# A change to a kernel

A Trainium2 kernel in Tile for eight cores. Each change is traced through the code before it is run; then its result is given, and at the end why.

## The inputs

From the reference program:

~~~python
kernel_name = 'mk_flamingo_gated_d1_seqx_r8_6c934b'
~~~

The reference program's inputs, by name, type and shape, before any split over the cores:

~~~text
x: bfloat16 [16, 128, 256]
ctx_2048: bfloat16 [16, 128, 256]
mask_Bx1x2048_fk1: bfloat16 [16, 1, 256]
g_xattn: bfloat16 [1]
g_ffn: bfloat16 [1]
L0_xattn_Wq: bfloat16 [128, 128]
L0_xattn_bq: bfloat16 [128]
L0_xattn_Wk: bfloat16 [128, 128]
L0_xattn_bk: bfloat16 [128]
L0_xattn_Wv: bfloat16 [128, 128]
L0_xattn_bv: bfloat16 [128]
L0_ffn_W_gate: bfloat16 [16, 256]
L0_ffn_W_qkv: bfloat16 [768, 256]
~~~

## The kernel

This version passes the check below.

~~~python
import math
from concourse import mybir
from concourse.masks import make_identity
F32 = mybir.dt.float32
BF16 = mybir.dt.bfloat16
U32 = mybir.dt.uint32
ALU = mybir.AluOpType
ACTF = mybir.ActivationFunctionType
AX = mybir.AxisListType
ENG = mybir.EngineType
CORES = ("core_a", "core_b", "hbm")
def input_shard_spec():
    return {
        "x": (CORES, None, None),
        "ctx_2048": (CORES, None, None),
        "mask_Bx1x2048_fk1": (CORES, None, None),
    }
def kernel(tc, ins, outs):
    nc = tc.nc
    out = outs[0]
    x, ctx, msk = ins["x"], ins["ctx_2048"], ins["mask_Bx1x2048_fk1"]
    with (
        tc.sbuf_pool(name="const", bufs=1) as cp,
        tc.sbuf_pool(name="work", bufs=2) as wp,
        tc.sbuf_pool(name="probs", bufs=4) as pp,
        tc.psum_pool(name="ps_s", bufs=2) as ps_s,
        tc.psum_pool(name="ps_o", bufs=2) as ps_o,
        tc.psum_pool(name="ps_m", bufs=2) as ps_m,
    ):
        sched = tc.manual_schedule(engines={ENG.PE, ENG.Activation, ENG.DVE, ENG.Pool, ENG.SP})
        sched.__enter__()
        x_sb = cp.tile([128, 2, 256], BF16, name="x_sb")
        c_sb = cp.tile([128, 2, 256], BF16, name="c_sb")
        w3 = cp.tile([128, 3, 128], BF16, name="w3")
        wqkv = cp.tile([128, 6, 256], BF16, name="wqkv")
        wg = cp.tile([16, 256], BF16, name="wg")
        bvrow = cp.tile([1, 128], BF16, name="bvrow")
        cbf = cp.tile([128, 8], BF16, name="cbf")
        ident = cp.tile([128, 128], BF16, name="ident")
        def col(ap):
            return ap.rearrange("(p a) -> p a", a=1)
        with nc.allow_non_contiguous_dma(reason="columns"):
            nc.sync.dma_start(out=x_sb[:, 0, :], in_=x[0])
            nc.scalar.dma_start(out=w3[:, 1, :], in_=ins["L0_xattn_Wk"][:, :])
            nc.scalar.dma_start(out=c_sb[:, 0, :], in_=ctx[0])
            nc.sync.dma_start(out=w3[:, 0, :], in_=ins["L0_xattn_Wq"][:, :])
            nc.sync.dma_start(out=cbf[:, 0:1], in_=col(ins["L0_xattn_bk"][:]))
            nc.sync.dma_start(out=cbf[:, 1:2], in_=col(ins["L0_xattn_bq"][:]))
            nc.scalar.preload_act_table_set("natural_log_exp_and_others")
            nc.sync.dma_start(out=w3[:, 2, :], in_=ins["L0_xattn_Wv"][:, :])
            nc.sync.dma_start(out=cbf[:, 2:6], in_=msk[:, :, :].rearrange("b a (s p) -> p (b a s)", p=128))
            nc.sync.dma_start(out=bvrow[0:1], in_=ins["L0_xattn_bv"][:].rearrange("(a f) -> a f", a=1))
            nc.sync.dma_start(out=c_sb[:, 1, :], in_=ctx[1])
            nc.sync.dma_start(out=x_sb[:, 1, :], in_=x[1])
            nc.sync.dma_start(out=cbf[:, 6:7], in_=col(ins["g_xattn"][:]).to_broadcast([128, 1]))
            nc.sync.dma_start(out=cbf[:, 7:8], in_=col(ins["g_ffn"][:]).to_broadcast([128, 1]))
            nc.sync.dma_start(out=wqkv[:], in_=ins["L0_ffn_W_qkv"][:, :].rearrange("(i p) c -> p i c", p=128))
            nc.sync.dma_start(out=wg[:], in_=ins["L0_ffn_W_gate"][:, :])
        make_identity(nc, ident[:])
        ones = cp.tile([1, 128], BF16, name="ones")
        nc.vector.memset(ones[:], 1.0)
        eps = cp.tile([128, 1], F32, name="eps")
        nc.vector.memset(eps[:], 1e-5)
        half = cp.tile([128, 1], F32, name="half")
        nc.vector.memset(half[:], -0.5)
        mcol = cp.tile([128, 1], BF16, name="mcol")
        nc.vector.memset(mcol[:], 1.0 / 256)
        def band(name, width, n):
            groups = 128 // (width * n)
            sel = cp.tile([128, n, groups], F32, name=name + "_s")
            nc.gpsimd.memset(sel[:], 1.0)
            for base, cm in ((0, 1), (width - 1, -1)):
                nc.gpsimd.affine_select(
                    out=sel[:], in_=sel[:], compare_op=ALU.is_ge, fill=0.0, base=base,
                    pattern=[[-width * cm, n], [-width * n * cm, groups]], channel_multiplier=cm,
                )
            m = cp.tile([128, n], F32, name=name)
            nc.vector.tensor_reduce(out=m[:], in_=sel[:], axis=AX.X, op=ALU.add)
            return m
        jmask = band("jmask", 8, 4)
        vmask = band("vmask", 16, 2)
        neg = cp.tile([128, 128], BF16, name="neg")
        nc.gpsimd.memset(neg[:], 0.0)
        nc.gpsimd.affine_select(
            out=neg[:], in_=neg[:], compare_op=ALU.is_ge, fill=-1.0e30, base=0,
            pattern=[[1, 128]], channel_multiplier=-1,
        )
        iota16 = cp.tile([128, 16], F32, name="iota16")
        nc.gpsimd.iota(iota16[:], pattern=[[1, 16]], base=0, channel_multiplier=0,
                       allow_small_or_imprecise_dtypes=True)
        vsh = [cp.tile([128, 17], BF16, name=f"vsh{b}") for b in range(2)]
        for b in range(2):
            nc.gpsimd.memset(vsh[b][:], 1.0)
        xn = cp.tile([128, 2, 256], BF16, name="xn")
        q_sb = cp.tile([128, 2, 256], BF16, name="q_sb")
        km = cp.tile([128, 4, 2, 256], BF16, name="km")
        vT = cp.tile([128, 2, 2, 16, 9], BF16, name="vT")
        w3T = cp.tile([128, 3, 128], BF16, name="w3T")
        cols = cp.tile([128, 8], F32, name="cols")
        kbias = cp.tile([128, 4], F32, name="kbias")
        gt = cp.tile([128, 2], F32, name="gt")
        tmg = cp.tile([128, 4], F32, name="tmg")
        xt_in = cp.tile([128, 2, 2, 128], BF16, name="xt_in")
        def bn(b):
            st = cp.tile([128, 6], F32, name=f"st{b}")
            mv = cp.tile([128, 2], F32, name=f"mv{b}")
            nc.vector.bn_stats(out=st[:], in_=x_sb[:, b, :])
            nc.vector.bn_aggr(out=mv[:], in_=st[:])
            return mv
        def normed(b, mv, rs):
            nc.vector.tensor_scalar(out=xn[:, b, :], in0=x_sb[:, b, :], scalar1=mv[:, 0:1], scalar2=rs[:],
                                    op0=ALU.subtract, op1=ALU.mult)
        mv0 = bn(0)
        ln0 = cp.tile([128, 1], F32, name="ln0")
        rs0 = cp.tile([128, 1], F32, name="rs0")
        nc.scalar.activation(out=ln0[:], in_=mv0[:, 1:2], func=ACTF.Ln, bias=eps[:])
        nc.scalar.activation(out=rs0[:], in_=ln0[:], func=ACTF.Exp, scale=-0.5)
        pw = ps_m.tile([128, 3, 128], BF16, tag="m", name="pw")
        nc.tensor.transpose(pw[:, 1, :], w3[:, 1, :], ident[:])
        nc.vector.tensor_copy(w3T[:, 1, :], pw[:, 1, :])
        nc.tensor.transpose(pw[:, 0, :], w3[:, 0, :], ident[:])
        nc.vector.tensor_copy(w3T[:, 0, :], pw[:, 0, :])
        pk0 = ps_o.tile([128, 256], F32, tag="o", name="pk0")
        nc.tensor.matmul(pk0[:], lhsT=w3T[:, 1, :], rhs=c_sb[:, 0, :], start=True, stop=True)
        normed(0, mv0, rs0)
        nc.vector.tensor_copy(cols[:, 0:2], cbf[:, 0:2])
        nc.vector.tensor_scalar(out=kbias[:], in0=jmask[:], scalar1=cols[:, 0:1], scalar2=None, op0=ALU.mult)
        pq0 = ps_o.tile([128, 256], F32, tag="o", name="pq0")
        nc.tensor.matmul(pq0[:], lhsT=w3T[:, 0, :], rhs=xn[:, 0, :], start=True, stop=True)
        nc.vector.tensor_scalar(out=km[:, 0, 0, :], in0=pk0[:], scalar1=cols[:, 0:1], scalar2=jmask[:, 0:1],
                                op0=ALU.add, op1=ALU.mult)
        nc.vector.tensor_scalar(out=q_sb[:, 0, :], in0=pq0[:], scalar1=cols[:, 1:2], scalar2=None, op0=ALU.add)
        for j in range(1, 4):
            nc.scalar.activation(out=km[:, j, 0, :], in_=pk0[:], func=ACTF.Identity, bias=kbias[:, j : j + 1],
                                 scale=jmask[:, j : j + 1])
        def v_weights():
            nc.tensor.transpose(pw[:, 2, :], w3[:, 2, :], ident[:])
            nc.vector.tensor_copy(w3T[:, 2, :], pw[:, 2, :])
            nc.vector.tensor_copy(cols[:, 2:8], cbf[:, 2:8])
        def v_project(b):
            pv = ps_m.tile([128, 2, 128], F32, tag="m", name="pv")
            for s in range(2):
                nc.tensor.matmul(pv[:, s, :], lhsT=c_sb[:, b, 128 * s : 128 * s + 128], rhs=w3T[:, 2, :],
                                 start=True, stop=False)
                nc.tensor.matmul(pv[:, s, :], lhsT=ones[0:1, 0:128], rhs=bvrow[0:1, :], start=False, stop=True)
            for s in range(2):
                mc = cols[:, 2 + 2 * b + s : 3 + 2 * b + s]
                nc.vector.tensor_scalar(out=vT[:, b, s, :, 0:8], in0=pv[:, s, :].rearrange("p (h d) -> p h d", d=8),
                                        scalar1=mc, scalar2=None, op0=ALU.mult)
                nc.gpsimd.tensor_copy(vT[:, b, s, :, 8], mc.to_broadcast([128, 16]))
        def gates():
            nc.scalar.activation(out=gt[:], in_=cols[:, 6:8], func=ACTF.Exp, scale=2.0)
            nc.vector.tensor_scalar(out=gt[:], in0=gt[:], scalar1=1.0, scalar2=None, op0=ALU.add)
            nc.vector.reciprocal(gt[:], gt[:])
            nc.vector.tensor_scalar(out=gt[:], in0=gt[:], scalar1=-2.0, scalar2=1.0, op0=ALU.mult, op1=ALU.add)
            nc.vector.tensor_scalar(out=tmg[:], in0=cols[:, 2:6], scalar1=gt[:, 0:1], scalar2=None, op0=ALU.mult)
        rs1 = cp.tile([128, 1], F32, name="rs1")
        def norm1():
            mv1 = bn(1)
            ve = cp.tile([128, 1], F32, name="ve")
            nc.vector.tensor_scalar(out=ve[:], in0=mv1[:, 1:2], scalar1=1e-5, scalar2=None, op0=ALU.add)
            nc.gpsimd.tensor_tensor(out=rs1[:], in0=ve[:], in1=half[:], op=ALU.pow)
            return mv1
        def qk1(mv1):
            normed(1, mv1, rs1)
            pk = ps_m.tile([128, 256], F32, tag="m", name="pk1")
            nc.tensor.matmul(pk[:], lhsT=w3T[:, 1, :], rhs=c_sb[:, 1, :], start=True, stop=True)
            pq = ps_m.tile([128, 256], F32, tag="m", name="pq1")
            nc.tensor.matmul(pq[:], lhsT=w3T[:, 0, :], rhs=xn[:, 1, :], start=True, stop=True)
            for j in range(4):
                nc.vector.tensor_scalar(out=km[:, j, 1, :], in0=pk[:], scalar1=cols[:, 0:1], scalar2=jmask[:, j : j + 1],
                                        op0=ALU.add, op1=ALU.mult)
            nc.vector.tensor_scalar(out=q_sb[:, 1, :], in0=pq[:], scalar1=cols[:, 1:2], scalar2=None, op0=ALU.add)
        def x_transposes():
            pt = ps_m.tile([128, 2, 2, 128], BF16, tag="m", name="ptx")
            for b in range(2):
                for ct in range(2):
                    nc.tensor.transpose(pt[:, b, ct, :], x_sb[:, b, 128 * ct : 128 * ct + 128], ident[:])
            nc.vector.tensor_copy(xt_in[:], pt[:])
        wT = cp.tile([128, 2, 785], BF16, name="wT")
        ws = cp.tile([128, 6], F32, name="ws")
        wgs = cp.tile([16, 1], F32, name="wgs")
        wc = cp.tile([128, 6, 256], BF16, name="wc")
        wgc = cp.tile([16, 256], BF16, name="wgc")
        def fw_sums(a):
            nc.vector.tensor_reduce(out=ws[:, 2 * a : 2 * a + 2], in_=wqkv[:, 2 * a : 2 * a + 2, :], axis=AX.X, op=ALU.add)
            nc.vector.tensor_scalar(out=ws[:, 2 * a : 2 * a + 2], in0=ws[:, 2 * a : 2 * a + 2], scalar1=-1.0 / 256,
                                    scalar2=None, op0=ALU.mult)
            if a == 0:
                nc.vector.tensor_reduce(out=wgs[:], in_=wg[:], axis=AX.X, op=ALU.add)
                nc.vector.tensor_scalar(out=wgs[:], in0=wgs[:], scalar1=-1.0 / 256, scalar2=None, op0=ALU.mult)
                nc.gpsimd.tensor_scalar(out=wgc[:], in0=wg[:], scalar1=wgs[:], scalar2=None, op0=ALU.add)
                nc.vector.memset(wT[:, :, 784:785], 1.0 / 256)
            for i in (2 * a, 2 * a + 1):
                nc.gpsimd.tensor_scalar(out=wc[:, i, :], in0=wqkv[:, i, :], scalar1=ws[:, i : i + 1], scalar2=None,
                                        op0=ALU.add)
        def fw_transposes(ct):
            pt = ps_m.tile([128, 1024], BF16, tag="m", name="pt")
            for i in range(6):
                nc.tensor.transpose(pt[:, 128 * i : 128 * i + 128], wc[:, i, 128 * ct : 128 * ct + 128], ident[:])
            nc.tensor.transpose(pt[:, 768:784], wgc[:, 128 * ct : 128 * ct + 128], ident[0:16, 0:16])
            nc.vector.tensor_copy(wT[:, ct, 0:256].rearrange("p (f g e) -> p f g e", f=2, g=4),
                                  pt[:, 0:256].rearrange("p (g f e) -> p f g e", f=2, g=4))
            nc.vector.tensor_copy(wT[:, ct, 256:768].rearrange("p (a d h) -> p a d h", a=2, d=16),
                                  pt[:, 256:768].rearrange("p (a h d) -> p a d h", a=2, d=16))
            nc.vector.tensor_copy(wT[:, ct, 768:784], pt[:, 768:784])
        every = [cp.tile([128, 8, 256], BF16, name=f"every{b}") for b in range(2)]
        mine = [cp.tile([128, 256], BF16, name=f"mine{b}") for b in range(2)]
        class Box:
            pass
        units = []
        for b in range(2):
            for pr in range(2):
                for j in range(4):
                    u = Box()
                    u.b, u.pr, u.j = b, pr, j
                    units.append(u)
        po = {}
        at = [cp.tile([128, 2, 16, 8], BF16, name=f"at{b}") for b in range(2)]
        xT = [cp.tile([128, 2, 128], BF16, name=f"xT{b}") for b in range(2)]
        def scores(u):
            u.sc = ps_s.tile([128, 2, 512], F32, tag="s", name="sc")
            for s in range(2):
                for gi in range(2):
                    g = 2 * u.pr + gi
                    nc.tensor.matmul(
                        u.sc[:, gi, 256 * s : 256 * s + 256],
                        lhsT=km[32 * g : 32 * g + 32, u.j, u.b, 128 * s : 128 * s + 128],
                        rhs=q_sb[32 * g : 32 * g + 32, u.b, :], start=True, stop=True,
                    )
        def expo(u):
            u.p = pp.tile([128, 2, 2, 256], BF16, tag="p", name="p")
            nc.scalar.activation(out=u.p[:].rearrange("p g s t -> p (g s t)"),
                                 in_=u.sc[:].rearrange("p g f -> p (g f)"),
                                 func=ACTF.Exp, scale=1.0 / math.sqrt(8.0))
        def values(u):
            if u.j == 0:
                po[u.b, u.pr] = ps_o.tile([128, 2, 8, 9], F32, tag="o", name="po")
            o = po[u.b, u.pr]
            for gi in range(2):
                hl = 4 * gi + u.j
                for tt in range(2):
                    for s in range(2):
                        nc.tensor.matmul(
                            o[:, tt, hl, :], lhsT=u.p[:, gi, s, 128 * tt : 128 * tt + 128],
                            rhs=vT[:, u.b, s, 8 * u.pr + hl, :], start=(s == 0), stop=(s == 1),
                        )
            if u.j == 3:
                rc = wp.tile([128, 2, 8], F32, tag="rc", name="rc")
                hs = slice(8 * u.pr, 8 * u.pr + 8)
                nc.vector.reciprocal(rc[:], o[:, :, :, 8])
                nc.vector.tensor_tensor(out=rc[:], in0=rc[:],
                                        in1=tmg[:, 2 * u.b : 2 * u.b + 2].unsqueeze(2).to_broadcast([128, 2, 8]), op=ALU.mult)
                nc.vector.tensor_tensor(out=at[u.b][:, :, hs, :], in0=o[:, :, :, 0:8],
                                        in1=rc[:].unsqueeze(3).to_broadcast([128, 2, 8, 8]), op=ALU.mult)
                cs = slice(64 * u.pr, 64 * u.pr + 64)
                nc.vector.tensor_tensor(out=xT[u.b][:, :, cs], in0=at[u.b][:, :, hs, :].rearrange("p t h d -> p t (h d)"),
                                        in1=xt_in[:, u.b, :, cs], op=ALU.add)
        ff = [Box(), Box()]
        def f_gate(b):
            f = ff[b]
            sq = cp.tile([128, 2, 128], BF16, name=f"sq{b}")
            if b == 1:
                nc.scalar.activation(out=sq[:], in_=xT[b][:], func=ACTF.Square)
            else:
                nc.gpsimd.tensor_tensor(out=sq[:], in0=xT[b][:], in1=xT[b][:], op=ALU.mult)
            f.pg = ps_m.tile([128, 18], F32, tag="m", name="pg")
            for ct in range(2):
                nc.tensor.matmul(f.pg[:, 0:17], lhsT=xT[b][:, ct, :], rhs=wT[:, ct, 768:785], start=(ct == 0), stop=(ct == 1))
            f.pkv = ps_o.tile([128, 2, 16, 16], F32, tag="o", name="pkv")
            def kv(a):
                for ct in range(2):
                    nc.tensor.matmul(f.pkv[:, a].rearrange("p d h -> p (d h)"), lhsT=xT[b][:, ct, :],
                                     rhs=wT[:, ct, 256 + 256 * a : 512 + 256 * a], start=(ct == 0), stop=(ct == 1))
            kv(0)
            for ct in range(2):
                nc.tensor.matmul(f.pg[:, 17:18], lhsT=sq[:, ct, :], rhs=mcol[:], start=(ct == 0), stop=(ct == 1))
            f.pq = ps_m.tile([128, 256], F32, tag="m", name="pqn")
            for ct in range(2):
                nc.tensor.matmul(f.pq[:], lhsT=xT[b][:, ct, :], rhs=wT[:, ct, 0:256], start=(ct == 0), stop=(ct == 1))
            kv(1)
        def f_pick(b):
            f = ff[b]
            m8 = cp.tile([128, 8], F32, name=f"m8{b}")
            nc.vector.max(out=m8[:], in_=f.pg[:, 0:16])
            i8 = cp.tile([128, 8], U32, name=f"i8{b}")
            nc.vector.max_index(out=i8[:], in_max=m8[:], in_values=f.pg[:, 0:16])
            f.ind = cp.tile([128, 16], BF16, name=f"ind{b}")
            nc.vector.tensor_scalar(out=f.ind[:], in0=iota16[:], scalar1=i8[:, 0:1], scalar2=None, op0=ALU.is_equal)
            st = cp.tile([128, 2], F32, name=f"s2{b}")
            nc.vector.tensor_copy(st[:], f.pg[:, 16:18])
            nv = cp.tile([128, 1], F32, name=f"nv{b}")
            nc.vector.scalar_tensor_tensor(out=nv[:], in0=st[:, 0:1], scalar=st[:, 0:1], in1=st[:, 1:2],
                                           op0=ALU.mult, op1=ALU.subtract)
            ln = cp.tile([128, 1], F32, name=f"lnf{b}")
            f.rs = cp.tile([128, 1], F32, name=f"rsf{b}")
            nc.scalar.activation(out=ln[:], in_=nv[:], func=ACTF.Ln, bias=eps[:], scale=-1.0)
            nc.scalar.activation(out=f.rs[:], in_=ln[:], func=ACTF.Exp, scale=-0.5)
            qn = cp.tile([128, 256], BF16, name=f"qn{b}")
            f.qn = qn
            if b == 1:
                nc.scalar.copy(qn[:], f.pq[:])
            indb = f.ind[:].unsqueeze(1).to_broadcast([128, 16, 16])
            f.indb = indb
            ksel = cp.tile([128, 16, 16], BF16, name=f"ksel{b}")
            ks = cp.tile([128, 16], BF16, name=f"ks{b}")
            nc.vector.tensor_tensor(out=ksel[:], in0=f.pkv[:, 0], in1=indb, op=ALU.mult)
            with nc.allow_low_precision(reason="one nonzero term"):
                nc.vector.tensor_reduce(out=ks[:], in_=ksel[:], axis=AX.X, op=ALU.add)
            ksr = cp.tile([128, 8, 16], BF16, name=f"ksr{b}")
            nc.vector.tensor_copy(ksr[:], ks[:].unsqueeze(1).to_broadcast([128, 8, 16]))
            f.ksr = ksr
            f.dr = cp.tile([128, 128], BF16, name=f"dr{b}")
            nc.vector.tensor_scalar(out=f.dr[:], in0=ident[:], scalar1=f.rs[:], scalar2=None, op0=ALU.mult)
            if b == 0:
                nc.vector.tensor_copy(qn[:], f.pq[:])
            f.m8 = m8
        def f_heads(b):
            f = ff[b]
            pks = ps_m.tile([128, 128], BF16, tag="m", name="pks")
            nc.tensor.transpose(pks[:], f.ksr[:].rearrange("p r d -> p (r d)"), ident[:])
            f.ksT = cp.tile([128, 128], BF16, name=f"ksT{b}")
            nc.vector.tensor_copy(f.ksT[:], pks[:])
            pqT = ps_m.tile([128, 2, 128], F32, tag="m", name="pqT")
            for hf in range(2):
                nc.tensor.matmul(pqT[:, hf, :], lhsT=f.qn[:, 128 * hf : 128 * hf + 128], rhs=f.dr[:], start=True, stop=True)
            f.qT = cp.tile([128, 2, 2, 128], BF16, name=f"qT{b}")
            for v in range(2):
                if b == 1 and v == 1:
                    nc.scalar.activation(out=f.qT[:, v], in_=pqT[:], func=ACTF.Copy, scale=vmask[:, v : v + 1])
                else:
                    nc.vector.tensor_scalar(out=f.qT[:, v], in0=pqT[:], scalar1=vmask[:, v : v + 1], scalar2=None,
                                            op0=ALU.mult)
            f.rs4 = cp.tile([128, 1], F32, name=f"rs4{b}")
            nc.vector.tensor_scalar(out=f.rs4[:], in0=f.rs[:], scalar1=0.25, scalar2=None, op0=ALU.mult)
            f.ng = cp.tile([128, 1], F32, name=f"ng{b}")
            nc.vector.tensor_scalar(out=f.ng[:], in0=f.m8[:, 0:1], scalar1=-1.0, scalar2=f.rs[:], op0=ALU.mult, op1=ALU.mult)
        def f_share(b):
            f = ff[b]
            eg = cp.tile([128, 16], F32, name=f"eg{b}")
            se = cp.tile([128, 1], F32, name=f"se{b}")
            nc.scalar.activation(out=eg[:], in_=f.lg[:], func=ACTF.Exp, bias=f.ng[:], scale=f.rs[:], accum_out=se[:])
            vsel = cp.tile([128, 16, 16], F32, name=f"vsel{b}")
            vs = cp.tile([128, 16], F32, name=f"vs{b}")
            nc.vector.tensor_tensor(out=vsel[:], in0=f.pkv[:, 1], in1=f.indb, op=ALU.mult)
            nc.vector.tensor_reduce(out=vs[:], in_=vsel[:], axis=AX.X, op=ALU.add)
            t1 = cp.tile([128, 1], F32, name=f"t1{b}")
            nc.vector.reciprocal(t1[:], se[:])
            nc.vector.tensor_scalar(out=t1[:], in0=t1[:], scalar1=f.rs[:], scalar2=gt[:, 1:2], op0=ALU.mult, op1=ALU.mult)
            nc.vector.tensor_scalar(out=vsh[b][:, 0:16], in0=vs[:], scalar1=t1[:], scalar2=None, op0=ALU.mult)
        def f_save(b):
            f = ff[b]
            f.lg = cp.tile([128, 16], F32, name=f"lgs{b}")
            nc.vector.tensor_copy(f.lg[:], f.pg[:, 0:16])
        def f_residual(b):
            f = ff[b]
            px = ps_m.tile([128, 256], F32, tag="m", name="px")
            for tt in range(2):
                nc.tensor.matmul(px[:, 128 * tt : 128 * tt + 128], lhsT=at[b][:, tt].rearrange("p h d -> p (h d)"),
                                 rhs=ident[:], start=True, stop=True)
            f.x1 = cp.tile([128, 256], F32, name=f"x1{b}")
            nc.vector.tensor_tensor(out=f.x1[:], in0=px[:], in1=x_sb[:, b, :], op=ALU.add)
        def f_scores(b, u):
            f = ff[b]
            f.sc = ps_s.tile([128, 2, 512], F32, tag="s", name="sf")
            for gi in range(2):
                nc.tensor.matmul(f.sc[:, gi, :], lhsT=ident[:],
                                 rhs=neg[:].unsqueeze(1).to_broadcast([128, 4, 128]), start=True, stop=True)
            for v in range(2):
                for gi in range(2):
                    g = 2 * u + gi
                    nc.tensor.matmul(f.sc[:, gi, 256 * v : 256 * v + 256],
                                     lhsT=f.ksT[32 * g : 32 * g + 32, :],
                                     rhs=f.qT[32 * g : 32 * g + 32, v].rearrange("p a q -> p (a q)"),
                                     start=False, stop=True, skip_group_check=True)
            return f.sc
        def f_exp(b, sc):
            f = ff[b]
            p = pp.tile([128, 2, 2, 2, 128], BF16, tag="p", name="pf")
            nc.scalar.activation(out=p[:].rearrange("p g v a q -> p (g v a q)"),
                                 in_=sc[:].rearrange("p g f -> p (g f)"), func=ACTF.Exp, scale=f.rs4[:])
            return p
        def f_values(b, u, p):
            f = ff[b]
            py = ps_o.tile([128, 8, 17], F32, tag="o", name="py")
            for gi in range(2):
                for hf in range(2):
                    for v in range(2):
                        hl = 4 * gi + 2 * hf + v
                        nc.tensor.matmul(py[:, hl, :], lhsT=p[:, gi, v, hf, :], rhs=vsh[b][:], start=True, stop=True)
            ry = wp.tile([128, 8], F32, tag="ry", name="ry")
            nc.vector.reciprocal(ry[:], py[:, :, 16])
            y = wp.tile([128, 8, 16], F32, tag="y", name="y")
            nc.vector.tensor_tensor(out=y[:], in0=py[:, :, 0:16], in1=ry[:].unsqueeze(2).to_broadcast([128, 8, 16]),
                                    op=ALU.mult)
            cs = slice(128 * u, 128 * u + 128)
            nc.vector.tensor_tensor(out=mine[b][:, cs], in0=f.x1[:, cs], in1=y[:].rearrange("p h d -> p (h d)"), op=ALU.add)
        def gather(b):
            with tc.collective(replica_groups=[list(range(8))], shared_outs=[every[b][:]], sems=1) as cc:
                (recv,) = cc.sems
                inc = cc.remote_dma_broadcast_einops(every[b][:], mine[b][:], remote_sem=recv, repeat="R p f -> S p R f")
                cc.wait_inc(recv, inc, acquire=[every[b][:]])
            nc.sync.dma_start(out=out[:, :, :].rearrange("(r k) p f -> k p r f", k=2)[b], in_=every[b][:])
        box = Box()
        def do_norm1():
            box.mv1 = norm1()
        after = {
            0: [v_weights, lambda: v_project(0)],
            1: [gates, do_norm1],
            2: [lambda: v_project(1), lambda: qk1(box.mv1)],
            3: [x_transposes, lambda: fw_sums(0)],
            4: [lambda: fw_sums(1)],
            5: [lambda: fw_sums(2)],
            7: [lambda: fw_transposes(0)],
            8: [lambda: fw_transposes(1)],
            9: [lambda: f_gate(0)],
            10: [lambda: f_save(0), lambda: f_pick(0)],
            11: [lambda: f_heads(0)],
            12: [lambda: f_share(0), lambda: f_residual(0)],
        }
        n = len(units)
        scores(units[0])
        for i in range(n):
            if i + 1 < n:
                scores(units[i + 1])
            expo(units[i])
            if i > 0:
                values(units[i - 1])
            for fn in after.get(i, ()):
                fn()
        s00 = f_scores(0, 0)
        p00 = f_exp(0, s00)
        values(units[n - 1])
        f_gate(1)
        s01 = f_scores(0, 1)
        f_save(1)
        f_pick(1)
        f_heads(1)
        p01 = f_exp(0, s01)
        f_values(0, 0, p00)
        s10 = f_scores(1, 0)
        p10 = f_exp(1, s10)
        s11 = f_scores(1, 1)
        f_share(1)
        f_values(0, 1, p01)
        p11 = f_exp(1, s11)
        f_residual(1)
        f_values(1, 0, p10)
        f_values(1, 1, p11)
        sched.__exit__(None, None, None)
        gather(0)
        gather(1)
~~~

## The check

Each version is built for the chip and then run in the instruction-level simulator with its race detector on. The run must end, and the outputs must be finite and agree with the reference within bounds. A version can fail by a data race, a semaphore race, a deadlock, NaN or inf, wrong values, a read of memory that it has not written, or a refusal by the build. The simulator fills memory that was never written with NaN and refuses most reads of bytes that still belong to an earlier tile. Tile gives a tile its slot at its first write; tiles of one tag take their slots in the order in which the code first writes them, while other ready work may be reordered; a deadlock over slots is found when the kernel is built.

## Change 1, to the kernel above

~~~diff
--- before.py
+++ after.py
@@ -161,15 +161,18 @@
             nc.vector.tensor_scalar(out=ve[:], in0=mv1[:, 1:2], scalar1=1e-5, scalar2=None, op0=ALU.add)
             nc.gpsimd.tensor_tensor(out=rs1[:], in0=ve[:], in1=half[:], op=ALU.pow)
             return mv1
-        def qk1(mv1):
-            normed(1, mv1, rs1)
+        k1 = cp.tile([128, 256], BF16, name="k1")
+        def keys1():
             pk = ps_m.tile([128, 256], F32, tag="m", name="pk1")
             nc.tensor.matmul(pk[:], lhsT=w3T[:, 1, :], rhs=c_sb[:, 1, :], start=True, stop=True)
+            nc.vector.tensor_scalar(out=k1[:], in0=pk[:], scalar1=cols[:, 0:1], scalar2=None, op0=ALU.add)
+            for j in range(4):
+                nc.gpsimd.tensor_scalar(out=km[:, j, 1, :], in0=k1[:], scalar1=jmask[:, j : j + 1], scalar2=None,
+                                        op0=ALU.mult)
+        def queries1(mv1):
+            normed(1, mv1, rs1)
             pq = ps_m.tile([128, 256], F32, tag="m", name="pq1")
             nc.tensor.matmul(pq[:], lhsT=w3T[:, 0, :], rhs=xn[:, 1, :], start=True, stop=True)
-            for j in range(4):
-                nc.vector.tensor_scalar(out=km[:, j, 1, :], in0=pk[:], scalar1=cols[:, 0:1], scalar2=jmask[:, j : j + 1],
-                                        op0=ALU.add, op1=ALU.mult)
             nc.vector.tensor_scalar(out=q_sb[:, 1, :], in0=pq[:], scalar1=cols[:, 1:2], scalar2=None, op0=ALU.add)
         def x_transposes():
             pt = ps_m.tile([128, 2, 2, 128], BF16, tag="m", name="ptx")
@@ -183,17 +186,17 @@
         wc = cp.tile([128, 6, 256], BF16, name="wc")
         wgc = cp.tile([16, 256], BF16, name="wgc")
         def fw_sums(a):
-            nc.vector.tensor_reduce(out=ws[:, 2 * a : 2 * a + 2], in_=wqkv[:, 2 * a : 2 * a + 2, :], axis=AX.X, op=ALU.add)
-            nc.vector.tensor_scalar(out=ws[:, 2 * a : 2 * a + 2], in0=ws[:, 2 * a : 2 * a + 2], scalar1=-1.0 / 256,
-                                    scalar2=None, op0=ALU.mult)
+            sl = slice(2 * a, 2 * a + 2)
+            nc.vector.tensor_reduce(out=ws[:, sl], in_=wqkv[:, sl, :], axis=AX.X, op=ALU.add)
+            nc.vector.tensor_scalar(out=ws[:, sl], in0=ws[:, sl], scalar1=-1.0 / 256, scalar2=None, op0=ALU.mult)
             if a == 0:
                 nc.vector.tensor_reduce(out=wgs[:], in_=wg[:], axis=AX.X, op=ALU.add)
                 nc.vector.tensor_scalar(out=wgs[:], in0=wgs[:], scalar1=-1.0 / 256, scalar2=None, op0=ALU.mult)
-                nc.gpsimd.tensor_scalar(out=wgc[:], in0=wg[:], scalar1=wgs[:], scalar2=None, op0=ALU.add)
+        def fw_centre(i):
+            nc.vector.tensor_scalar(out=wc[:, i, :], in0=wqkv[:, i, :], scalar1=ws[:, i : i + 1], scalar2=None, op0=ALU.add)
+            if i == 0:
+                nc.vector.tensor_scalar(out=wgc[:], in0=wg[:], scalar1=wgs[:], scalar2=None, op0=ALU.add)
                 nc.vector.memset(wT[:, :, 784:785], 1.0 / 256)
-            for i in (2 * a, 2 * a + 1):
-                nc.gpsimd.tensor_scalar(out=wc[:, i, :], in0=wqkv[:, i, :], scalar1=ws[:, i : i + 1], scalar2=None,
-                                        op0=ALU.add)
         def fw_transposes(ct):
             pt = ps_m.tile([128, 1024], BF16, tag="m", name="pt")
             for i in range(6):
@@ -405,18 +408,20 @@
         def do_norm1():
             box.mv1 = norm1()
         after = {
-            0: [v_weights, lambda: v_project(0)],
-            1: [gates, do_norm1],
-            2: [lambda: v_project(1), lambda: qk1(box.mv1)],
-            3: [x_transposes, lambda: fw_sums(0)],
-            4: [lambda: fw_sums(1)],
-            5: [lambda: fw_sums(2)],
-            7: [lambda: fw_transposes(0)],
-            8: [lambda: fw_transposes(1)],
-            9: [lambda: f_gate(0)],
-            10: [lambda: f_save(0), lambda: f_pick(0)],
-            11: [lambda: f_heads(0)],
-            12: [lambda: f_share(0), lambda: f_residual(0)],
+            0: [v_weights, lambda: v_project(0), do_norm1],
+            1: [keys1],
+            2: [gates, lambda: queries1(box.mv1)],
+            3: [lambda: v_project(1), x_transposes],
+            4: [lambda: fw_sums(0), lambda: fw_sums(1)],
+            5: [lambda: fw_sums(2), lambda: fw_centre(0)],
+            6: [lambda: fw_centre(1), lambda: fw_centre(2), lambda: fw_centre(3)],
+            7: [lambda: fw_centre(4), lambda: fw_centre(5)],
+            8: [lambda: fw_transposes(0)],
+            9: [lambda: fw_transposes(1)],
+            11: [lambda: f_gate(0)],
+            12: [lambda: f_save(0), lambda: f_pick(0)],
+            13: [lambda: f_heads(0)],
+            14: [lambda: f_share(0), lambda: f_residual(0)],
         }
         n = len(units)
         scores(units[0])
~~~

### Trace

1. The hunks, in order.
 - `qk1` is split. `keys1` has PSUM tile `pk1` (tag `m`), a new SBUF tile `k1` [128,256] BF16, one VectorE add, and four GpSimd multiplies into `km[:, j, 1, :]`. `queries1` has `normed(1, ...)`, `pq1` (tag `m`), and the write of `q_sb[:, 1, :]`.
 - `fw_sums` loses the writes of `wgc` and `wc` and the memset of `wT[:, :, 784:785]`. The new `fw_centre(i)` does these on VectorE.
 - The `after` table moves: norm1 to 0, keys1 to 1, gates and queries1 to 2, v_project(1) to 3, sums to 4 and 5, centring to 5 through 7, transposes to 8 and 9, f_gate(0) to 11, then 12, 13 and 14.

2. `keys1`, operands. `k1` is written by `nc.vector.tensor_scalar(out=k1[:], in0=pk[:], scalar1=cols[:, 0:1], ...)`, a single PSUM tensor input and an SBUF output. GpSimd then reads `k1[:]` and `jmask[:, j : j + 1]`. Does GpSimd touch PSUM, which the Trainium skill's PSUM page forbids? No: `k1` and `jmask` come from `cp`, and `km` does too. VectorE does the PSUM read. The operands share partition 0 and span 128 rows. `jmask` is F32 [128,1], the form that `ws[:, i : i + 1]` had on the same GpSimd instruction before. This closes on the pools of the tiles.

3. `keys1`, values. The earlier form computed (pk + bk) times mask in fp32 and rounded once to BF16. Now the sum is rounded to BF16 and then multiplied. Does the extra rounding matter? `band` fills `sel` with 1.0 or 0.0 through two `affine_select`s, and `tensor_reduce` sums over groups. For `band("jmask", 8, 4)`, groups is 4, and partition p falls in exactly one (n, group) cell because 8·4·4 = 128. So `jmask` is 0 or 1, and a BF16 number times 0 or 1 is exact. Values are unchanged.

4. `k1`, write before read. `k1` is a single tile with one write and four reads, all following it in code. The name `k1` is shared with no other tile: the per-batch names give `ks1`, `ksT1`, `ksel1`, `ksr1`, `mv1`, `x11`, `t11`, but no `k1`. The growth is 512 bytes per partition. The GpSimd reads follow a VectorE write, a tracked cross-engine dependency for which Tile emits the semaphore.

5. `box.mv1`. `do_norm1` runs at i=0 and `queries1(box.mv1)` is a lambda evaluated at i=2, so the attribute exists. `rs1` is written by the GpSimd pow at i=0 and read by `normed(1, mv1, rs1)` at i=2. `cols[:, 1:2]`, used by the `q_sb[:, 1, :]` write, comes from `nc.vector.tensor_copy(cols[:, 0:2], cbf[:, 0:2])` before the loop. No other caller of `qk1` remains.

6. Consumers of batch 1. Unit 8 is the first with b=1. `scores(units[8])` is called at i=7 and reads `km[:, 0, 1, ...]` (written at 1) and `q_sb[:, 1, :]` (written at 2). `values(units[8])` runs at i=9 and reads `vT[:, 1, ...]`, written by v_project(1) at 3, which reads `cols[:, 4:6]` from v_weights at 0. All are earlier in code.

7. `gates` moved from 1 to 2. Who reads `tmg` first? `values` with `u.j == 3`, unit 3, called at i=4. `gates` at 2 has written all four columns from `cols[:, 2:6]`. The same unit reads `xt_in`, which `x_transposes` writes at 3; the functions of trip 3 come before `values(units[3])` in trip 4. `gt[:, 1:2]` is read in `f_share` at 14. This closes.

8. The feed-forward weights. `fw_sums(0)` and `fw_sums(1)` at 4 fill `ws[:, 0:4]` and `wgs`; `fw_sums(2)` at 5 fills `ws[:, 4:6]`. `fw_centre(0)` at 5 comes after it and writes `wc[:, 0]`, `wgc`, and the 784 column. Trip 6 writes `wc` 1, 2, 3; trip 7 writes 4, 5. `fw_transposes(0)` at 8 reads all six slabs and `wgc`, so no slab is left as NaN. `fw_transposes(1)` is at 9. The memset touches only column 784, while `fw_transposes` writes 0:784, so nothing overwrites it.

9. `fw_centre` legality on VectorE. `in0` is BF16 SBUF, `scalar1` an F32 [128,1] pointer and the output BF16 SBUF; for `wgc` all three span 16 partitions from 0. The VectorE page allows a pointer scalar at its own dtype, and one scalar leaves no dtype clash. Could the write of `ws` by the preceding VectorE op be read stale as a pointer scalar? That page warns that its DRAIN does not protect such a read, so a semaphore is needed. Tile tracks RAW dependences through the tile's access history and emits the waits, and `ws` is an ordinary tile in a pool. Closed by that tracking.

10. Slots of tag `m`, two banks, in first-write order: pw→0, pv(0)→1, pk1→0, pq1→1, pv(1)→0, ptx→1, pt→0, pt→1, pg0→0, pqn0→1, pks0→0, pqT0→1, px0→0, pg1→1, pqn1→0. Does any first write need a reader that comes later in code?
 - pk1 at i=1 needs pw finished: the last reader is `w3T[:, 2, :]` in v_weights at 0.
 - pq1 at 2 needs pv(0) read at 0.
 - pv(1) at 3 needs pk1 read: one VectorE add at 1.
 - ptx needs pq1 read at 2.
 - pt at 8 needs pv(1) at 3; pt at 9 needs ptx at 3.
 - pg0 at 11 needs the pt of 8; pqn0 at 11 needs the pt of 9.
 - pks0 at 13 needs pg0's readers, `f_save(0)` and `f_pick(0)`, at 12.
 - pqT0 needs pqn0, copied to `qn` at 12.
 - px0 at 14 needs pks0, copied at 13.
 - pg1 after the loop needs pqT0, read at 13; pqn1 needs px0, read at 14.
 None waits forward.

11. Slots of tag `o`: pk0 and pq0 take one each, then po(0,0)→0 at i=1, po(0,1)→1 at 5, po(1,0)→0 at 9. Moving f_gate(0) from 9 to 11 raises a question: does pkv0 still come before po(1,1), and is its slot free? pkv0→1 at 11 needs po(0,1), finished by `values(units[7])` at 8. po(1,1) comes first at 13 through `values(units[12])` and takes 0 after po(1,0), finished by unit 11 at 12. pkv1, after the loop, takes 1 and needs pkv0, whose last reader is `f_share(0)` at 14. py(0,0) takes 0 after `values(units[15])`, which precedes it. The last py's order is untouched. No cycle.

12. Later f work for batch 0. f_gate(0) at 11 reads `xT[0]`, complete after `values(units[7])` at 8, and `wT` after 9. `f_scores(0, 0)`, after the loop, reads `ksT` and `qT` from 13. `f_exp` reads `rs4` from 13, and `f_values(0, 0, p00)` reads `vsh[0]` and `f.x1` from 14. `f_share(0)` reads `f.lg` and `f.ng` from 12 and 13. The last trip is i=15, so every key up to 14 runs.

13. Engine order and deadlock. Each engine takes code order, and every wait found in steps 5 to 12 points to earlier code, so no ring of queues can form. The ScalarE sequence only moves one Exp, and the functions remain within Exp, Ln and fillers. No collective, semaphore or output line changes.

14. Weighing. No fault was met. The riskiest new access is GpSimd writing `km[:, j, 1, :]` from `k1`; it is closed by the VectorE add that moves PSUM to SBUF first, with its only reader at i=7. Next is the delayed f_gate(0), closed by po(1,0) finishing at 12 and pkv0 at 14. The forecast is a pass.

Verdict before the run: it passes the check (chance of passing: 93 in 100).

### Result

The version passed the check.

## Why change 1 passed

A near version read memory that it had not written, or went out of bounds:

~~~text
concourse.bass_interp.WorkerFailure: Worker process crashed during simulation: 1 (exit code 1), 2 (exit code 1), 3 (exit code 1), 4 (exit code 1), 5 (exit code 1), 6 (exit code 1), 7 (exit code 1), 8 (exit code 1)
Worker 1 raised RuntimeError: Attempt to read data for sbuf tensor xt_in_182 (id: 35) accessed memory that's uninitialized
(The other workers' errors are in this exception's `raised`, and on stderr.)
~~~

From that version to this one:

~~~diff
--- before.py
+++ after.py
@@ -412,6 +412,6 @@
             1: [keys1],
             2: [gates, lambda: queries1(box.mv1)],
-            3: [lambda: v_project(1), lambda: fw_sums(0)],
-            4: [x_transposes, lambda: fw_sums(1)],
+            3: [lambda: v_project(1), x_transposes],
+            4: [lambda: fw_sums(0), lambda: fw_sums(1)],
             5: [lambda: fw_sums(2), lambda: fw_centre(0)],
             6: [lambda: fw_centre(1), lambda: fw_centre(2), lambda: fw_centre(3)],
~~~

The riskiest placement is `x_transposes`, the only writer of `xt_in`. Its only reader is the last line of `values`, `in1=xt_in[:, u.b, :, cs]`, reached when `u.j == 3`.

The loop calls `values(units[i - 1])` before it runs `after.get(i, ())`. Unit 3 is the first with `u.j == 3`, so the first read stands in trip 4, ahead of that trip's functions. The writer must therefore stand in trip 3 or earlier. The line `3: [lambda: v_project(1), x_transposes]` meets that: the copy `nc.vector.tensor_copy(xt_in[:], pt[:])` comes one trip before the read.

The near version had `4: [x_transposes, lambda: fw_sums(1)]`. There the read precedes the write in code, and its run stopped with a read of uninitialized `xt_in_182`. The message names the tensor but not the reading instruction; the code leaves only the add in `values`.

The deciding rule comes from the code's loop order and the message: a dependency makes a read wait only for a write that stands earlier in the code. The other moved producers also precede their readers: `tmg` in trip 2, `km` and `q_sb` for batch 1 in trips 1 and 2, and all six `wc` slabs by trip 7, before `fw_transposes(0)` in trip 8.

On a chip. No chip run of this version is shown, and a pass in the simulator leaves that open.

The trace in hindsight. The forecast was right. Step 7 decided it: `x_transposes` at 3 precedes `values(units[3])` in trip 4.

Step 13 is false in "only moves one Exp": the Exp of `gates`, the Ln and Exp of `f_pick(0)` and the Exp of `f_share(0)` all move, four activations. Step 14 is false in "its only reader at i=7": `km[:, j, 1, :]` is read by the scores of units 8 to 15, issued in trips 7 to 14. Step 14 also ranks that write as riskiest, while the near version broke at `xt_in`.

Step 10's list stops at `pqn1`, leaving out the later `pks`, `pqT` and `px` of batch 1; their slots' readers also stand earlier. The pass settles that the new slot order builds.

To carry over. When helper calls move between trips of an unrolled schedule, find for each moved producer its first reader's trip, and check whether that reader runs before or after the helpers of the same trip.
